# Reordering the attention-phase software pipeline on the Pool, Scalar, Vector and Tensor engines, with group picking moved one step later

A Trainium2 kernel in raw Bass, reviewed for correctness before it was run.

## The reference

~~~python
import numpy as np
import jax
import jax.numpy as jnp
def _softmax(x, axis=-1):
    return jax.nn.softmax(x, axis=axis)
def _gelu(x):
    return jax.nn.gelu(x, approximate=True)
def _silu(x):
    return jax.nn.silu(x)
def _sigmoid(x):
    return jax.nn.sigmoid(x)
def _layernorm(x, axis=-1, eps=1e-05):
    m = jnp.mean(x, axis=axis, keepdims=True)
    v = jnp.var(x, axis=axis, keepdims=True)
    return (x - m) / jnp.sqrt(v + eps)
def _scatter_add(tgt, idx, src, axis=0):
    return tgt.at[idx].add(src)
def _segment_sum(src, seg, n):
    return jax.ops.segment_sum(src, seg, n)
kernel_name = 'mk_seq_preln_d1_jaxref_r8_1fc711'
def setup_inputs(seed: int=0):
    np.random.seed(seed)
    _w = jnp.asarray
    def _L0_attn_setup():
        import jax, jax.numpy as jnp
        import numpy as np
        B, S, D_MODEL, D_K = (4, 256, 128, 1)
        D_QKV = D_MODEL * D_K
        MASK_NEG = -9000000000000000.0
        def _scaled_dot_product_attention(q, k, v):
            d_k = k.shape[-1]
            scores = jnp.einsum('bqd,bkd->bqk', q, k) / jnp.sqrt(jnp.float32(d_k))
            scores = jnp.triu(scores, k=0)
            scores = jnp.where(scores == 0, MASK_NEG, scores)
            attn = jax.nn.softmax(scores, axis=-1)
            return jnp.einsum('bqk,bkd->bqd', attn, v)
        key = jax.random.key(seed)
        kx, kw = jax.random.split(key)
        x = jax.random.normal(kx, (B, S, D_MODEL), dtype=jnp.float32)
        W = jax.random.normal(kw, (D_MODEL, 3 * D_QKV), dtype=jnp.float32) * (1.0 / np.sqrt(D_MODEL))
        return {'x': x, 'W': W}
    _L0_attn_in = _L0_attn_setup()
    def _L0_ffn_setup():
        import jax, jax.numpy as jnp
        import numpy as np
        D_MODEL = 128
        FFN_DIM = 256
        NUM_EXPERTS = 8
        NUM_GROUPS = 4
        EXPERTS_PER_GROUP = NUM_EXPERTS // NUM_GROUPS
        TOP_K = 2
        GROUPS_TOP_K = 1
        EPS = 1e-09
        def _topk_normalized(scores, k):
            vals, idx = jax.lax.top_k(scores, k)
            vals = vals / (jnp.sum(vals, axis=-1, keepdims=True) + EPS)
            return (vals, idx)
        key = jax.random.key(seed)
        ks = jax.random.split(key, 6)
        B, S = (2, 128)
        x = jax.random.normal(ks[0], (B, S, D_MODEL), dtype=jnp.float32)
        sd = 0.02
        macro_w = jax.random.normal(ks[1], (D_MODEL, NUM_GROUPS), dtype=jnp.float32) * sd
        micro_w = jax.random.normal(ks[2], (NUM_GROUPS, D_MODEL, EXPERTS_PER_GROUP), dtype=jnp.float32) * sd
        gate_w = jax.random.normal(ks[3], (NUM_EXPERTS, D_MODEL, FFN_DIM), dtype=jnp.float32) * sd
        up_w = jax.random.normal(ks[4], (NUM_EXPERTS, D_MODEL, FFN_DIM), dtype=jnp.float32) * sd
        down_w = jax.random.normal(ks[5], (NUM_EXPERTS, FFN_DIM, D_MODEL), dtype=jnp.float32) * sd
        return {'x': x, 'macro_w': macro_w, 'micro_w': micro_w, 'gate_w': gate_w, 'up_w': up_w, 'down_w': down_w}
    _L0_ffn_in = _L0_ffn_setup()
    _d = {'L0_attn_x': _L0_attn_in['x'], 'L0_attn_W': _L0_attn_in['W'], 'L0_ffn_macro_w': _L0_ffn_in['macro_w'], 'L0_ffn_micro_w': _L0_ffn_in['micro_w'], 'L0_ffn_gate_w': _L0_ffn_in['gate_w'], 'L0_ffn_up_w': _L0_ffn_in['up_w'], 'L0_ffn_down_w': _L0_ffn_in['down_w']}
    _x0 = _d['L0_attn_x']
    _d['L0_attn_x'] = jax.random.normal(jax.random.fold_in(jax.random.key(seed), 1), (16, 512, 128), dtype=_x0.dtype)
    del _x0
    return _d
def reference(L0_attn_x, L0_attn_W, L0_ffn_macro_w, L0_ffn_micro_w, L0_ffn_gate_w, L0_ffn_up_w, L0_ffn_down_w):
    def _L0_attn_ref(x, W):
        import jax, jax.numpy as jnp
        import numpy as np
        B, S, D_MODEL, D_K = (4, 256, 128, 1)
        D_QKV = D_MODEL * D_K
        MASK_NEG = -9000000000000000.0
        def _scaled_dot_product_attention(q, k, v):
            d_k = k.shape[-1]
            scores = jnp.einsum('bqd,bkd->bqk', q, k) / jnp.sqrt(jnp.float32(d_k))
            scores = jnp.triu(scores, k=0)
            scores = jnp.where(scores == 0, MASK_NEG, scores)
            attn = jax.nn.softmax(scores, axis=-1)
            return jnp.einsum('bqk,bkd->bqd', attn, v)
        qkv = jnp.einsum('bsd,df->bsf', x, W)
        q, k, v = jnp.split(qkv, 3, axis=-1)
        return _scaled_dot_product_attention(q, k, v)
    def _L0_ffn_ref(x, macro_w, micro_w, gate_w, up_w, down_w):
        import jax, jax.numpy as jnp
        import numpy as np
        D_MODEL = 128
        FFN_DIM = 256
        NUM_EXPERTS = 8
        NUM_GROUPS = 4
        EXPERTS_PER_GROUP = NUM_EXPERTS // NUM_GROUPS
        TOP_K = 2
        GROUPS_TOP_K = 1
        EPS = 1e-09
        def _topk_normalized(scores, k):
            vals, idx = jax.lax.top_k(scores, k)
            vals = vals / (jnp.sum(vals, axis=-1, keepdims=True) + EPS)
            return (vals, idx)
        B, S, D = x.shape
        T = B * S
        xf = x.reshape(T, D)
        macro_scores = jax.nn.sigmoid(xf @ macro_w)
        mv, mi = _topk_normalized(macro_scores, GROUPS_TOP_K)
        macro_full = jnp.sum(jax.nn.one_hot(mi, NUM_GROUPS, dtype=xf.dtype) * mv[..., None], axis=1)
        micro_scores = jax.nn.sigmoid(jnp.einsum('td,gde->tge', xf, micro_w))
        uv, ui = _topk_normalized(micro_scores, TOP_K)
        micro_full = jnp.sum(jax.nn.one_hot(ui, EXPERTS_PER_GROUP, dtype=xf.dtype) * uv[..., None], axis=2)
        w = (macro_full[:, :, None] * micro_full).reshape(T, NUM_EXPERTS)
        gate = jax.nn.silu(jnp.einsum('td,edf->tef', xf, gate_w))
        up = jnp.einsum('td,edf->tef', xf, up_w)
        h = gate * up
        out = jnp.einsum('te,tef,efd->td', w, h, down_w)
        return out.reshape(B, S, D)
    x = L0_attn_x
    x = x + _L0_attn_ref(_layernorm(x, axis=-1), L0_attn_W)
    x = x + _L0_ffn_ref(_layernorm(x, axis=-1), L0_ffn_macro_w, L0_ffn_micro_w, L0_ffn_gate_w, L0_ffn_up_w, L0_ffn_down_w)
    return x
_drawn_inputs = setup_inputs
def setup_inputs(seed=0):
    import zlib
    import numpy as np
    out = dict(_drawn_inputs(seed))
    spreads = {}
    factors = {'L0_ffn_macro_w': 8.0,
     'L0_ffn_micro_w': 8.0,
     'L0_ffn_gate_w': 8.0,
     'L0_ffn_up_w': 8.0,
     'L0_ffn_down_w': 8.0}
    for name, (base, spread) in spreads.items():
        noise = np.random.default_rng([zlib.crc32(name.encode()), seed]).standard_normal(out[name].shape)
        drawn = base * np.exp(spread * noise) if base else spread * noise
        out[name] = jnp.asarray(drawn.astype(out[name].dtype))
    for name, factor in factors.items():
        out[name] = (out[name] * factor).astype(out[name].dtype)
    return out
~~~

## The kernel before

This version passed the check below.

Parts that the change does not touch are left out, as marked.

~~~python
import concourse.bass as bass
from concourse import mybir
from contextlib import ExitStack
F32 = mybir.dt.float32
F32R = mybir.dt.float32r
BF16 = mybir.dt.bfloat16
F16 = mybir.dt.float16
I32 = mybir.dt.int32
ALU = mybir.AluOpType
ACT = mybir.ActivationFunctionType
AX = mybir.AxisListType
P = 128
class Turn:
    def __init__(self, ring, trip, off):
        self.ring, self.trip, self.off = ring, trip, off
        self.buf = off % ring
        self.number = off if isinstance(trip, int) else ring * trip + off
        self.round = off // ring if isinstance(trip, int) else trip + off // ring
    def __add__(self, d):
        return Turn(self.ring, self.trip, self.off + d)
    def __sub__(self, d):
        return self + -d
# ... lines 23 to 26 left out
def preln_attention_moe_kernel(nc, x_d, w_d, macro_d, micro_d, gate_d, up_d, down_d, out_d):
    B, S, D = x_d.shape
    NT = S // P
    T = B * S
    G, _, EPG = micro_d.shape
    F = gate_d.shape[2]
    EF = EPG * F
    NC = EF // P
    NL = G + G * EPG
    SCALE = 1.0 / float(D) ** 0.5
    MASKED = -2.0 ** 53
    ALL_MASKED = 1e14
    LN_EPS, TOP_EPS = 1e-5, 1e-9
    WIDTH = [S - P * i for i in range(NT)]
    OFF = [sum(WIDTH[:i]) for i in range(NT)]
    SW = sum(WIDTH)
    NEGMEAN, RSTD, WGT, TOKEN, RW = D, D + 1, D + 2, D + 4, D + 8
    REGION = T + P
    SLOTS = T // P + G - 1
    ROWS = G * REGION + (G - 1) * P
    R1 = 3
    R2 = 8
    STEPS = [list(range(-1, 6)), (2, 5), list(range(15, 20))]
    assert B == 16 and NT == 4 and R1 * 5 + 1 == B and SLOTS == 67
    scratch = nc.dram_tensor("sorted_rows", [ROWS, RW], F32).ap()
    ctx = ExitStack()
    with ctx:
        def sb(name, shape, dt=F32):
            return ctx.enter_context(nc.sbuf_tensor(name, shape, dt))
        def sem(name):
            return ctx.enter_context(nc.semaphore(name))
# ... lines 58 to 149 left out
        bank = [ctx.enter_context(nc.psum_tensor(f"bank{i}", [P, 512], F32)) for i in range(8)]
# ... lines 151 to 224 left out
        N_CONST = 9
        LN1, RES, X1, LN2, ROUTE, COUNT, RSTD1, RSTD2 = 4, 2, 14, 4, 15, 3, 4, 3
        TABLE = 12
# ... lines 228 to 304 left out
        def _(pool):
# ... lines 306 to 346 left out
                pool.wait_ge(rstd1, n.count(RSTD1, 1))
                nc.gpsimd.tensor_tensor(norm1s[n.buf][:, :, 1], vareps1[:, :], halfneg[:, :], ALU.pow).then_inc(rstd1, 1)
                pool.wait_ge(rstd1, n.count(RSTD1, 3))
                nc.gpsimd.tensor_tensor(norm1s[n.buf][:, :, 0], negmean1[:, :], norm1s[n.buf][:, :, 1],
                                        ALU.mult).then_inc(rstd1, 1)
            def deviations2(n):
                pool.wait_ge(x1_step, n.count(X1, X1))
                if n.has(1):
                    pool.wait_ge(rstd2, n.count(RSTD2, 0))
                end_waits(pool)
                nc.gpsimd.tensor_scalar(vareps2[:, :], meanvar2[:, :, 1], LN_EPS, None, ALU.add).then_inc(rstd2, 1)
                nc.gpsimd.tensor_scalar(row[n.buf][:, :, NEGMEAN], meanvar2[:, :, 0], -1.0, None, ALU.mult).then_inc(rstd2, 1)
                pool.wait_ge(rstd2, n.count(RSTD2, 1))
                nc.gpsimd.tensor_tensor(row[n.buf][:, :, RSTD], vareps2[:, :], halfneg[:, :], ALU.pow).then_inc(rstd2, 1)
            def scatter(n):
                pool.wait_ge(place_step, n.count(2, 2))
                pool.wait_ge(route, n.count(ROUTE, ROUTE))
                pool.wait_ge(tokens_noted, n.count(1, 1))
                pool.wait_ge(rstd2, n.count(RSTD2, RSTD2))
                end_waits(pool)
                for i in range(NT):
                    nc.gpsimd.indirect_dma_start(
                        out=scratch, out_offset=bass.IndirectOffsetOnAxis(ap=place[n.buf][:, i:i + 1], axis=0),
                        in_=row[n.buf][:, i, :], in_offset=None).then_inc(scattered[n.buf], 16)
            def residual(n):
                pool.wait_ge(masked_found, n.count(1, 1))
                pool.wait_ge(vt_done, n.count(1, 1))
                if n.has(R1):
                    pool.wait_ge(x1_step, (n - R1).count(X1, X1))
                nc.gpsimd.tensor_tensor(resid[n.buf][:, :, :], vtot[n.buf][:, None, :].to_broadcast([P, NT, D]),
                                        u512[n.buf][:, :, None].to_broadcast([P, NT, D]), ALU.mult).then_inc(resid_step, 1)
                pool.wait_ge(res_in[n.buf], n.round * 16 + 16)
                pool.wait_ge(resid_step, n.count(RES, 1))
                nc.gpsimd.tensor_tensor(resid[n.buf][:, :, :], resid[n.buf][:, :, :], xres[n.buf][:, :, :],
                                        ALU.add).then_inc(resid_step, 1)
            def count(n):
                pool.wait_ge(route, n.count(ROUTE, 7))
                pk = pick[n.buf]
                nc.gpsimd.tensor_tensor(pairs[:, :, :], pk[:, 0:2, :], pk[:, 2:4, :], ALU.add).then_inc(counted, 1)
                pool.wait_ge(counted, n.count(COUNT, 1))
                nc.gpsimd.tensor_tensor(four[:, :], pairs[:, 0, :], pairs[:, 1, :], ALU.add).then_inc(counted, 1)
                pool.wait_ge(counted, n.count(COUNT, 2))
                nc.gpsimd.tensor_tensor(carry[(n + 1).buf][:, :], carry[n.buf][:, :], four[:, :], ALU.add).then_inc(counted, 1)
            def token_numbers(n):
                if n.has(R1):
                    pool.wait_ge(scattered[n.buf], (n - R1).round * 16 * NT + 16 * NT)
                end_waits(pool)
                ids = row[n.buf][:, :, TOKEN].bitcast(I32)
                nc.gpsimd.tensor_scalar(ids, ids, float(R1 * S), None, ALU.add).then_inc(tokens_noted, 1)
            def step(k):
                if live(k, 3):
                    deviations2(k - 3)
                if live(k, 4):
                    count(k - 4)
                if live(k, 2):
                    residual(k - 2)
                if live(k, -1):
                    deviations1(k + 1)
                if live(k, 4):
                    scatter(k - 4)
                if live(k, 2):
                    token_numbers(k - 2)
            attention_steps(pool, step)
            def normalise(s):
                pool.wait_ge(rows_in[s.buf], s.round * 16 + 16)
                if s.has(R2):
                    pool.wait_ge(yT_ready, (s - R2).count(1, 1))
                end_waits(pool)
                rt = rowin[s.buf]
                nc.gpsimd.tensor_scalar(yn[s.buf][:, :], rt[:, 0:D], rt[:, NEGMEAN:NEGMEAN + 1], rt[:, RSTD:RSTD + 1],
                                        ALU.add, ALU.mult).then_inc(yn_done, 1)
            def send(s):
                pool.wait_ge(out_done, s.count(1, 1))
                end_waits(pool)
                nc.gpsimd.indirect_dma_start(
                    out=out_d.rearrange("b s d -> (b s) d"),
                    out_offset=bass.IndirectOffsetOnAxis(ap=rowin[s.buf][:, TOKEN:TOKEN + 1].bitcast(I32), axis=0),
                    in_=outb[s.buf][:, :], in_offset=None, bounds_check=T - 1, oob_is_err=False
                ).then_inc(out_sent[s.buf], 16)
            AHEAD = R2 // 2
            for s in range(AHEAD):
                normalise(Turn(R2, 0, s))
            for s in range(AHEAD):
                normalise(Turn(R2, 0, s + AHEAD))
                send(Turn(R2, 0, s))
            with pool.Fori(0, 7) as trip:
                for r in range(R2):
                    normalise(Turn(R2, trip, R2 + r))
                    send(Turn(R2, trip, AHEAD + r))
            for s in range(7 * R2 + AHEAD, SLOTS):
                if s + AHEAD < SLOTS:
                    normalise(Turn(R2, 0, s + AHEAD))
                send(Turn(R2, 0, s))
            for r in range(R2):
                pool.wait_ge(out_sent[r], 16 * ((SLOTS - 1 - r) // R2 + 1))
        @block.scalar
        def _(act):
            act.dma_start(wqkv[:, :], w_d).then_inc(w_in, 16)
            act.dma_start(wrout[:, 0:G], macro_d).then_inc(r_in, 16)
            act.dma_start(wrout[:, G:NL].rearrange("p (g e) -> p g e", e=EPG),
                          micro_d.rearrange("g p e -> p g e")).then_inc(r_in, 16)
            for v, dst in enumerate((wqT, wkT)):
                act.wait_ge(wT_ready, 1)
                nc.scalar.activation(dst[:, :], ps_z[:, v * D:(v + 1) * D], ACT.Copy).then_inc(wT_done, 1)
            act.wait_ge(wqk_ready, 1)
            nc.scalar.activation(wqk[:, :], ps_s[0][:, 0:D], ACT.Copy).then_inc(wqk_done, 1)
            def softmax_exp(n, i):
                act.wait_ge(s_masked, n.count(NT, i + 1))
                nc.scalar.activation(probs[n.buf][:, OFF[i]:OFF[i] + WIDTH[i]], negs[i % 2][:, 0:WIDTH[i]], ACT.Exp,
                                     bias=negmax[n.buf][:, i:i + 1], scale=-1.0,
                                     accum_out=psums[n.buf][:, i:i + 1]).then_inc(p_done, 1)
            def copy_probsT(n, m):
                act.wait_ge(pT_ready, n.count(NT, m + 1))
                w = S - m * P
                nc.scalar.activation(probsT[m][:, 0:w], ps_pt[m % 2][:, 0:w], ACT.Copy).then_inc(pT_done, 1)
            def copy_x2T(n):
                act.wait_ge(x2T_ready, n.count(1, 1))
                nc.scalar.activation(x2T[:, :], ps_tr[:, :], ACT.Copy).then_inc(x2T_done, 1)
            def exp_logits(n):
                act.wait_ge(log_ready, n.count(1, 1))
                if n.has(1):
                    act.wait_ge(route, (n - 1).count(ROUTE, 1))
                nc.scalar.activation(elog[:, :, :], ps_log, ACT.Exp, scale=-1.0).then_inc(exp_done, 1)
            def copy_zT(n):
                act.wait_ge(z_ready, n.count(1, 1))
                nc.scalar.activation(zT[:, :], ps_z[:, :], ACT.Copy).then_inc(z_done, 1)
            def copy_xT(n):
                act.wait_ge(xT_ready, n.count(1, 1))
                nc.scalar.activation(xnT[n.buf][:, :], ps_tr[:, :], ACT.Copy,
                                     accum_out=xsum[n.buf][:, :]).then_inc(xT_done, 1)
            def copy_vtot(n):
                act.wait_ge(vt_ready, n.count(1, 1))
                if n.has(R1):
                    act.wait_ge(resid_step, (n - R1).count(RES, RES))
                nc.scalar.activation(vtot[n.buf][:, :], ps_vtot, ACT.Copy).then_inc(vt_done, 1)
            def upper_weights(g):
                act.wait_ge(e_in[g], 16 * 3)
                nc.scalar.activation(wguh[:, g, :], wgu[:, g, :], ACT.Copy).then_inc(wh_done, 1)
                nc.scalar.activation(wds[:, g, :, 0, :], wd[:, g, :, :], ACT.Copy).then_inc(wh_done, 1)
            def norm1(n):
                act.wait_ge(rstd1, n.count(RSTD1, RSTD1))
                if n.has(R1):
                    act.wait_ge(z_ready, (n - R1).count(1, 1))
                for i in range(NT):
                    nc.scalar.activation(xn[n.buf][:, i, :], xin[n.buf][:, i, :], ACT.Identity,
                                         bias=norm1s[n.buf][:, i, 0:1], scale=norm1s[n.buf][:, i, 1:2]).then_inc(ln1_norm, 1)
            def copy_q(n):
                act.wait_ge(q_ready, n.count(1, 1))
                nc.scalar.activation(qT[n.buf][:, :], ps_o[:, :], ACT.Copy).then_inc(q_done, 1)
            def step(k):
                if isinstance(k.trip, int) and k.off == 0:
                    upper_weights(0)
                if isinstance(k.trip, int) and k.off == B + 2:
                    upper_weights(2)
                    upper_weights(3)
                if live(k, 2):
                    copy_probsT(k - 2, 0)
                    copy_probsT(k - 2, 1)
                    copy_probsT(k - 2, 2)
                if live(k, 1):
                    softmax_exp(k - 1, 0)
                if live(k, 2):
                    copy_probsT(k - 2, 3)
                if live(k, 3):
                    copy_x2T(k - 3)
                if live(k, 2):
                    copy_zT(k - 2)
                if live(k, 0):
                    norm1(k)
                if live(k, 1):
                    softmax_exp(k - 1, 1)
                    softmax_exp(k - 1, 2)
                if live(k, 3):
                    exp_logits(k - 3)
                if live(k, 0):
                    copy_xT(k)
                if live(k, 1):
                    softmax_exp(k - 1, 3)
                    copy_vtot(k - 1)
                if live(k, 0):
                    copy_q(k)
                if isinstance(k.trip, int) and k.off == 0:
                    upper_weights(1)
            attention_steps(act, step)
            act.wait_ge(consts, N_CONST)
            nc.scalar.activation(silu_first[:, :], ones[:, 0:1], ACT.Silu)
            def step2(s):
                if slot_live(s, -1):
                    n = s + 1
                    act.wait_ge(yT_ready, n.count(1, 1))
                    if n.has(2):
                        act.wait_ge(u_ready, (n - 2).count(1, 1))
                    nc.scalar.activation(yh[n.buf % 2][:, :], ps_y[:, 0:P], ACT.Copy).then_inc(yh_done, 1)
                if slot_live(s, 0):
                    act.wait_ge(g_ready, s.count(1, 1))
                    if s.has(2):
                        act.wait_ge(h_done, (s - 2).count(EPG, EPG))
                    nc.scalar.activation(act_g[s.buf % 2][:, :], ps_g[s.buf % 2][:, :], ACT.Silu).then_inc(silu_done, 1)
                if slot_live(s, 1):
                    n = s - 1
                    act.wait_ge(hT_ready, n.count(1, 1))
                    if n.has(2):
                        act.wait_ge(y_ready, (n - 2).count(1, 1))
                    nc.scalar.activation(hh[n.buf % 2][:, :], ps_ht[:, :], ACT.Copy).then_inc(hh_done, 1)
            expert_steps(act, step2)
        @block.vector
        def _(dve):
            def place_rows(n):
                dve.wait_ge(pos_ready, n.count(1, 1))
                nc.vector.tensor_tensor(posm[:, :, :], ps_pos, pick[n.buf][:, :, :], ALU.mult).then_inc(place_step, 1)
                yield
                dve.wait_ge(place_step, n.count(2, 1))
                with nc.allow_low_precision(reason="whole numbers below 2**24, summed in float32"):
                    nc.vector.tensor_reduce(out=place[n.buf][:, :], in_=posm[:, :, :], op=ALU.add,
                                            axis=AX.X).then_inc(place_step, 1)
                yield
            def mask_scores(n, i):
                dve.wait_ge(s_ready, n.count(NT, i + 1))
                w = WIDTH[i]
                nc.vector.tensor_scalar(zmask[i % 2][:, 0:w], ps_s[i % 2][:, 0:w], 0.0, MASKED, ALU.is_equal,
                                        ALU.mult).then_inc(zero_found, 1)
                yield
                dve.wait_ge(zero_found, n.count(NT, i + 1))
                if n.has(1) or i >= 2:
                    dve.wait_ge(p_done, n.count(NT, i - 1))
                end_waits(dve)
                nc.vector.tensor_tensor_reduce(out=negs[i % 2][:, 0:w], in0=ps_s[i % 2][:, 0:w],
                                               in1=zmask[i % 2][:, 0:w], scale=-SCALE, scalar=3.0e38,
                                               op0=ALU.add, op1=ALU.min,
                                               accum_out=negmax[n.buf][:, i:i + 1]).then_inc(s_masked, 1)
                yield
            def find_masked(n):
                dve.wait_ge(s_masked, n.count(NT, NT))
                if n.has(R1):
# ... lines 581 to 583 left out
                yield
            def stats1(n):
                dve.wait_ge(x_in[n.buf], n.round * 16 + 16)
                if n.has(1):
# ... lines 588 to 598 left out
            def norm2(n):
# ... lines 600 to 602 left out
                for i in range(NT):
                    nc.vector.tensor_scalar(xn2[n.buf][:, i, :], row[n.buf][:, i, 0:D], row[n.buf][:, i, NEGMEAN:NEGMEAN + 1],
                                            row[n.buf][:, i, RSTD:RSTD + 1], ALU.add, ALU.mult).then_inc(ln2_norm, 1)
                    yield
            def new_x(n):
                dve.wait_ge(p_done, n.count(NT, NT))
                nc.vector.reciprocal(rsum[:, :], psums[n.buf][:, :]).then_inc(x1_step, 1)
# ... lines 610 to 635 left out
            def routed(n, done):
                dve.wait_ge(route, n.count(ROUTE, done))
            def pick_group(n):
                def after(done):
                    routed(n, done)
# ... lines 641 to 648 left out
                yield
                after(3)
                nc.vector.tensor_tensor(istop[:, :, :], sig[:, :, 0:G], top[:, :, None].to_broadcast([P, NT, G]),
                                        ALU.is_equal).then_inc(route, 1)
                yield
                after(4)
                nc.vector.tensor_tensor(rank[:, :, :], istop[:, :, :], prefer[:, :, :], ALU.mult).then_inc(route, 1)
                yield
                after(5)
                nc.vector.tensor_reduce(out=toprank[:, :], in_=rank[:, :, :], op=ALU.max, axis=AX.X).then_inc(route, 1)
                yield
                after(6)
                nc.vector.tensor_tensor(pick[n.buf][:, :, :], rank[:, :, :],
                                        toprank[:, :, None].to_broadcast([P, NT, G]), ALU.is_equal).then_inc(route, 1)
                yield
            def pick_experts(n):
                def after(done):
                    routed(n, done)
                after(7)
                nc.vector.tensor_tensor(micro[:, :, :, :], sig[:, :, G:NL].rearrange("p i (g e) -> p i g e", e=EPG),
                                        pick[n.buf][:, :, :, None].to_broadcast([P, NT, G, EPG]),
                                        ALU.mult).then_inc(route, 1)
                nc.vector.tensor_scalar(tope[:, :], top[:, :], TOP_EPS, None, ALU.add).then_inc(route, 1)
                yield
                after(9)
                nc.vector.tensor_reduce(out=msel[:, :, :], in_=micro[:, :, :, :].rearrange("p i g e -> p i e g"),
                                        op=ALU.add, axis=AX.X).then_inc(route, 1)
                yield
                after(10)
                nc.vector.tensor_tensor(msum[:, :], msel[:, :, 0], msel[:, :, 1], ALU.add).then_inc(route, 1)
                yield
                after(11)
                nc.vector.scalar_tensor_tensor(out=wden[:, :], in0=msum[:, :], scalar=TOP_EPS, in1=tope[:, :],
                                               op0=ALU.add, op1=ALU.mult).then_inc(route, 1)
                yield
                after(12)
                nc.vector.reciprocal(wrec[:, :], wden[:, :]).then_inc(route, 1)
                yield
                after(13)
                nc.vector.tensor_tensor(wtop[:, :], wrec[:, :], top[:, :], ALU.mult).then_inc(route, 1)
                yield
                after(14)
                nc.vector.tensor_tensor(row[n.buf][:, :, WGT:WGT + EPG], msel[:, :, :],
                                        wtop[:, :, None].to_broadcast([P, NT, EPG]), ALU.mult).then_inc(route, 1)
                yield
            def lower_weights(g):
                dve.wait_ge(wh_done, 2 * g + 1)
                nc.vector.tensor_tensor(wgul[:, g, :], wgu[:, g, :], wguh[:, g, :].bitcast(F32),
                                        ALU.subtract).then_inc(wl_done, 1)
                dve.wait_ge(wh_done, 2 * g + 2)
                nc.vector.tensor_tensor(wds[:, g, :, 1, :], wd[:, g, :, :], wds[:, g, :, 0, :].bitcast(F32),
                                        ALU.subtract).then_inc(wl_done, 1)
            ORDER = "s w s w s w s w 0 w p w 0 w p m m m m e s s s s 1 1 2 x x 2 x x x x 3 r x r x 3 r x r x x x r x x r u r"
            def step(k):
                kinds = {"p": (4, lambda: place_rows(k - 4)), "m": (3, lambda: norm2(k - 3)),
                         "u": (1, lambda: find_masked(k - 1)), "s": (-1, lambda: stats1(k + 1)), "r": (3, lambda: pick_group(k - 3)), "w": (4, lambda: pick_experts(k - 4)), "x": (2, lambda: new_x(k - 2))}
                for i in range(NT):
                    kinds[str(i)] = (1, lambda i=i: mask_scores(k - 1, i))
                going = {c: make() for c, (late, make) in kinds.items() if live(k, late)}
                for c in ORDER.split():
                    if c in going:
                        next(going[c], None)
                    if c == "e" and isinstance(k.trip, int) and k.off == B + 2:
                        lower_weights(2)
                        lower_weights(3)
                if isinstance(k.trip, int) and k.off == 0:
                    lower_weights(0)
                    lower_weights(1)
            dve.wait_ge(consts, N_CONST)
            attention_steps(dve, step)
            def after(done):
                dve.wait_ge(table, done)
            dve.wait_ge(end_ready, 1)
            nc.vector.tensor_copy(padat[:, :], ps_end[0:1, :]).then_inc(table, 1)
            nc.vector.tensor_copy(ends[:, :], ps_end[0:1, :]).then_inc(table, 1)
            after(2)
            nc.vector.tensor_tensor(tilehit[:, :, :], tileat[:, :, :], ends[:, :, None].to_broadcast([1, G, T // P]),
                                    ALU.is_lt).then_inc(table, 1)
            after(3)
            nc.vector.tensor_reduce(out=tiles[:, :], in_=tilehit[:, :, :], op=ALU.add, axis=AX.X).then_inc(table, 1)
            after(4)
            nc.vector.tensor_scalar(skip[:, :], tiles[:, :], -float(P), float(REGION), ALU.mult, ALU.add).then_inc(table, 1)
            nc.vector.tensor_tensor_scan(out=tcum[:, :], data0=ones[0:1, 0:G], data1=tiles[:, :], initial=0.0,
                                         op0=ALU.mult, op1=ALU.add).then_inc(table, 1)
            after(6)
            nc.vector.tensor_tensor(past[:, :, :], slotno[:, :, :], tcum[:, :, None].to_broadcast([1, G, SLOTS]),
                                    ALU.is_ge).then_inc(table, 1)
            after(7)
            nc.vector.tensor_tensor(pastskip[:, :, :], past[:, :, :], skip[:, :, None].to_broadcast([1, G, SLOTS]),
                                    ALU.mult).then_inc(table, 1)
            nc.vector.tensor_reduce(out=grp_f[:, :], in_=past[:, :, :].rearrange("p g s -> p s g"), op=ALU.add,
                                    axis=AX.X).then_inc(table, 1)
            after(9)
            nc.vector.tensor_scalar(slot_group[:, :], grp_f[:, :], float(G - 1), None, ALU.min).then_inc(table, 1)
            nc.vector.tensor_reduce(out=rowsum[:, :], in_=pastskip[:, :, :].rearrange("p g s -> p s g"), op=ALU.add,
                                    axis=AX.X).then_inc(table, 1)
            after(11)
            nc.vector.scalar_tensor_tensor(out=slot_row[:, :], in0=slotno[:, 0, :], scalar=float(P), in1=rowsum[:, :],
                                           op0=ALU.mult, op1=ALU.add).then_inc(table, 1)
            def step2(s):
                if slot_live(s, -1):
                    n = s + 1
                    dve.wait_ge(yh_done, n.count(1, 1))
                    nc.vector.tensor_tensor(yl[n.buf % 2][:, :], ps_y[:, 0:P], yh[n.buf % 2][:, :].bitcast(F32),
                                            ALU.subtract).then_inc(yl_done, 1)
                if slot_live(s, 0):
                    dve.wait_ge(silu_done, s.count(1, 1))
                    dve.wait_ge(u_ready, s.count(1, 1))
# ... lines 757 to 778 left out
        def _(pe):
# ... lines 780 to 786 left out
            pe.wait_ge(r_in, 32)
            def positions(n):
                pe.wait_ge(route, n.count(ROUTE, 7))
                if n.has(1):
# ... lines 791 to 828 left out
            def transpose_x2(n):
                pe.wait_ge(ln2_norm, n.count(LN2, LN2))
                if live(n, -2):
                    pe.wait_ge(xT_done, (n + 2).count(1, 1))
                elif n.has(1):
                    pe.wait_ge(x2T_done, n.count(1, 0))
                for i in range(NT):
                    last = nc.tensor.transpose(ps_tr[:, i * P:(i + 1) * P], xn2[n.buf][:, i, :], ident[:, :])
                last.then_inc(x2T_ready, 1)
            def logits(n):
                pe.wait_ge(x2T_done, n.count(1, 1))
                if n.has(1):
                    pe.wait_ge(place_step, (n - 1).count(2, 1))
                else:
                    pe.wait_ge(vt_done, (n + 1).count(1, 1))
                for i in range(NT):
                    last = nc.tensor.matmul(ps_log[:, i, :], x2T[:, i * P:(i + 1) * P], wrout[:, :],
                                            start=True, stop=True)
                last.then_inc(log_ready, 1)
            def transpose_x(n):
                pe.wait_ge(ln1_norm, n.count(LN1, LN1))
                if n.has(3):
                    pe.wait_ge(x2T_done, (n - 3).count(1, 1))
                elif n.has(1):
                    pe.wait_ge(xT_done, n.count(1, 0))
                for i in range(NT):
                    last = nc.tensor.transpose(ps_tr[:, i * P:(i + 1) * P], xn[n.buf][:, i, :], ident[:, :])
                last.then_inc(xT_ready, 1)
            def queries(n):
                pe.wait_ge(xT_done, n.count(1, 1))
                if n.has(2):
                    pe.wait_ge(x1_step, (n - 2).count(X1, 2 + NT))
                elif n.has(1):
                    pe.wait_ge(q_done, n.count(1, 0))
                nc.tensor.matmul(ps_o[:, :], wqk[:, :], xnT[n.buf][:, :], start=True, stop=True).then_inc(q_ready, 1)
            def value_total(n):
                if n.has(2):
                    pe.wait_ge(exp_done, (n - 2).count(1, 1))
                nc.tensor.matmul(ps_vtot, xsum[n.buf][:, 0:1].to_broadcast([P, P]), wqkv[:, 2 * D:3 * D],
                                 start=True, stop=True).then_inc(vt_ready, 1)
            def attend(n):
                pe.wait_ge(z_done, n.count(1, 1))
                if live(n, -1):
                    pe.wait_ge(q_done, (n + 1).count(1, 1))
                else:
                    pe.wait_ge(x1_step, (n - 1).count(X1, 2 + NT))
                for i in range(NT):
                    last = nc.tensor.matmul(ps_o[:, i * D:(i + 1) * D], zT[:, i * P:(i + 1) * P],
                                            wqkv[:, 2 * D:3 * D], start=True, stop=True)
                last.then_inc(o_ready, 1)
            def step(k):
                if live(k, 2):
                    transpose_probs(k - 2, 0)
                if live(k, 1):
                    scores(k - 1, 0)
                if live(k, 4):
                    positions(k - 4)
                if live(k, 2):
                    transpose_probs(k - 2, 1)
                    weigh(k - 2, 0)
                    transpose_probs(k - 2, 2)
                    transpose_probs(k - 2, 3)
                    weigh(k - 2, 1)
                if live(k, 1):
                    scores(k - 1, 1)
                if live(k, 2):
                    weigh(k - 2, 2)
                    weigh(k - 2, 3)
                if live(k, 3):
                    transpose_x2(k - 3)
                if live(k, 1):
                    scores(k - 1, 2)
                if live(k, 2):
                    attend(k - 2)
                if live(k, 3):
                    logits(k - 3)
                if live(k, 0):
                    transpose_x(k)
                if live(k, 1):
                    scores(k - 1, 3)
                    value_total(k - 1)
                if live(k, 0):
                    queries(k)
            attention_steps(pe, step)
            pe.wait_ge(counted, B * COUNT)
            pe.wait_ge(place_step, 2 * B)
            nc.tensor.matmul(ps_end, ones[:, :], carry[B % R1][:, :], start=True, stop=True).then_inc(end_ready, 1)
            pe.wait_ge(wl_done, 2 * G)
            pe.wait_ge(table, TABLE)
            def group_of(s):
                return pe.value_load(slot_group[0:1, bass.ds(s.number, 1)], min_val=0, max_val=G - 1)
            def split_matmul(out, hi, lo, whi, wlo, start, stop):
                nc.tensor.matmul(out, hi, whi, start=start, stop=False)
                nc.tensor.matmul(out, hi, wlo, start=False, stop=False)
                return nc.tensor.matmul(out, lo, whi, start=False, stop=stop)
            loaded = {}
            def step2(s):
                if slot_live(s, 0):
                    g = loaded[isinstance(s.trip, int), s.off] = group_of(s)
                if slot_live(s, -1):
                    n = s + 1
                    pe.wait_ge(yn_done, n.count(1, 1))
                    if n.has(1):
                        pe.wait_ge(yl_done, n.count(1, 0))
                    nc.tensor.transpose(ps_y[:, 0:P], yn[n.buf][:, :], ident[:, :]).then_inc(yT_ready, 1)
                if slot_live(s, 0):
                    b = s.buf % 2
                    pe.wait_ge(yl_done, s.count(1, 1))
                    if s.has(2):
                        pe.wait_ge(silu_done, (s - 2).count(1, 1))
                    split_matmul(ps_g[b][:, :], yh[b][:, :], yl[b][:, :],
                                 wguh[:, bass.ds(g, 1), 0:EF].rearrange("p g f -> p (g f)"),
                                 wgul[:, bass.ds(g, 1), 0:EF].rearrange("p g f -> p (g f)"),
                                 True, True).then_inc(g_ready, 1)
                if slot_live(s, 2):
                    here = isinstance(s.trip, int), s.off - 2
                    gd = loaded[here] if here in loaded else group_of(s - 2)
                if slot_live(s, 1):
                    n = s - 1
                    pe.wait_ge(h_done, n.count(EPG, EPG))
                    if n.has(1):
                        pe.wait_ge(hl_done, n.count(1, 0))
                    for c in range(NC):
                        last = nc.tensor.transpose(ps_ht[:, c * P:(c + 1) * P], hid[n.buf % 2][:, c * P:(c + 1) * P],
                                                   ident[:, :])
                    last.then_inc(hT_ready, 1)
                if slot_live(s, 0):
                    if s.has(2):
                        pe.wait_ge(h_done, (s - 2).count(EPG, EPG))
                    split_matmul(ps_u[b][:, :], yh[b][:, :], yl[b][:, :],
                                 wguh[:, bass.ds(g, 1), EF:2 * EF].rearrange("p g f -> p (g f)"),
                                 wgul[:, bass.ds(g, 1), EF:2 * EF].rearrange("p g f -> p (g f)"),
                                 True, True).then_inc(u_ready, 1)
                if slot_live(s, 2):
# ... lines 963 to 976 left out
_INS = ['L0_attn_x', 'L0_attn_W', 'L0_ffn_macro_w', 'L0_ffn_micro_w', 'L0_ffn_gate_w', 'L0_ffn_up_w', 'L0_ffn_down_w']
_OUTS = [((16, 512, 128), 'float32')]
def kernel(**inputs):
# ... lines 980 to 985 left out
    for name in _INS:
        a = _np.ascontiguousarray(inputs[name])
        arrays[f"in_{name}_dram"] = a
        args.append(nc.dram_tensor(f"in_{name}_dram", a.shape, _mybir.dt.from_np(a.dtype), kind="ExternalInput").ap())
    for i, (shape, dtype) in enumerate(_OUTS):
        dt = _mybir.dt.from_np(_np.dtype(dtype))
        args.append(nc.dram_tensor(f"out_{i}_dram", shape, dt, kind="ExternalOutput").ap())
# ... lines 993 to 997 left out
~~~

## The change

The change rebalances one step of the attention pipeline. `pick_group` moves from lateness 3 to lateness 4, so the routing chain no longer sits at the tail of the Vector engine's step. The logits and their exponential go to the end of the Tensor and Scalar steps, and the x2 transposes, position matmuls and copies are placed where their inputs should already be ready. `count` joins `scatter` on Pool, and the `ORDER` string interleaves the routing with the statistics, masking and residual work.

~~~diff
--- before.py
+++ after.py
@@ -395,15 +395,14 @@
                 nc.gpsimd.tensor_scalar(ids, ids, float(R1 * S), None, ALU.add).then_inc(tokens_noted, 1)
             def step(k):
                 if live(k, 3):
                     deviations2(k - 3)
-                if live(k, 4):
-                    count(k - 4)
                 if live(k, 2):
                     residual(k - 2)
                 if live(k, -1):
                     deviations1(k + 1)
                 if live(k, 4):
+                    count(k - 4)
                     scatter(k - 4)
                 if live(k, 2):
                     token_numbers(k - 2)
             attention_steps(pool, step)
@@ -506,26 +505,26 @@
                 if live(k, 1):
                     softmax_exp(k - 1, 0)
                 if live(k, 2):
                     copy_probsT(k - 2, 3)
-                if live(k, 3):
-                    copy_x2T(k - 3)
-                if live(k, 2):
                     copy_zT(k - 2)
                 if live(k, 0):
                     norm1(k)
                 if live(k, 1):
                     softmax_exp(k - 1, 1)
+                if live(k, 3):
+                    copy_x2T(k - 3)
+                if live(k, 1):
                     softmax_exp(k - 1, 2)
-                if live(k, 3):
-                    exp_logits(k - 3)
                 if live(k, 0):
                     copy_xT(k)
                 if live(k, 1):
+                    copy_vtot(k - 1)
                     softmax_exp(k - 1, 3)
-                    copy_vtot(k - 1)
                 if live(k, 0):
                     copy_q(k)
+                if live(k, 3):
+                    exp_logits(k - 3)
                 if isinstance(k.trip, int) and k.off == 0:
                     upper_weights(1)
             attention_steps(act, step)
             act.wait_ge(consts, N_CONST)
@@ -697,12 +696,12 @@
                                         ALU.subtract).then_inc(wl_done, 1)
                 dve.wait_ge(wh_done, 2 * g + 2)
                 nc.vector.tensor_tensor(wds[:, g, :, 1, :], wd[:, g, :, :], wds[:, g, :, 0, :].bitcast(F32),
                                         ALU.subtract).then_inc(wl_done, 1)
-            ORDER = "s w s w s w s w 0 w p w 0 w p m m m m e s s s s 1 1 2 x x 2 x x x x 3 r x r x 3 r x r x x x r x x r u r"
+            ORDER = "r s r s r s r s r 0 r s s 0 r s s w m w m w m w m e 1 w p 1 w p 2 w x x 2 x x x x 3 x x 3 x x u x x x x"
             def step(k):
                 kinds = {"p": (4, lambda: place_rows(k - 4)), "m": (3, lambda: norm2(k - 3)),
-                         "u": (1, lambda: find_masked(k - 1)), "s": (-1, lambda: stats1(k + 1)), "r": (3, lambda: pick_group(k - 3)), "w": (4, lambda: pick_experts(k - 4)), "x": (2, lambda: new_x(k - 2))}
+                         "u": (1, lambda: find_masked(k - 1)), "s": (-1, lambda: stats1(k + 1)), "r": (4, lambda: pick_group(k - 4)), "w": (4, lambda: pick_experts(k - 4)), "x": (2, lambda: new_x(k - 2))}
                 for i in range(NT):
                     kinds[str(i)] = (1, lambda i=i: mask_scores(k - 1, i))
                 going = {c: make() for c, (late, make) in kinds.items() if live(k, late)}
                 for c in ORDER.split():
@@ -880,34 +879,34 @@
                 if live(k, 2):
                     transpose_probs(k - 2, 0)
                 if live(k, 1):
                     scores(k - 1, 0)
-                if live(k, 4):
-                    positions(k - 4)
                 if live(k, 2):
                     transpose_probs(k - 2, 1)
                     weigh(k - 2, 0)
                     transpose_probs(k - 2, 2)
                     transpose_probs(k - 2, 3)
                     weigh(k - 2, 1)
+                if live(k, 4):
+                    positions(k - 4)
                 if live(k, 1):
                     scores(k - 1, 1)
                 if live(k, 2):
                     weigh(k - 2, 2)
                     weigh(k - 2, 3)
-                if live(k, 3):
-                    transpose_x2(k - 3)
                 if live(k, 1):
                     scores(k - 1, 2)
                 if live(k, 2):
                     attend(k - 2)
                 if live(k, 3):
-                    logits(k - 3)
-                if live(k, 0):
-                    transpose_x(k)
+                    transpose_x2(k - 3)
                 if live(k, 1):
                     scores(k - 1, 3)
                     value_total(k - 1)
+                if live(k, 0):
+                    transpose_x(k)
+                if live(k, 3):
+                    logits(k - 3)
                 if live(k, 0):
                     queries(k)
             attention_steps(pe, step)
             pe.wait_ge(counted, B * COUNT)
~~~

## The check

The check is the build for the chip, then a run in the instruction-level simulator with its race detector on. The run must end, and the outputs must be finite and agree with the reference within bounds. The ways it can end:

A. it passes
B. a data race: two accesses to the same memory (SBUF, PSUM or DRAM) that nothing orders, a PSUM bank conflict among them
C. a semaphore race: a wait that different increments can meet, or an increment or clear that is not ordered with a wait and can change what the wait sees
D. deadlock or hang: instructions wait on each other for ever, whether the build finds the cycle, the simulator stops, or the run times out
E. NaN or inf turns up in an output or on the way
F. wrong values: finite, but they differ from the reference by more than the check allows
G. a read of memory that was never written or still holds another tile's data, or an access out of bounds
H. the build refuses the kernel: no space, an operand or instruction that the hardware rules do not allow, or a check of the builder such as low-precision accumulation
I. the chip stops the program with an error

## The review, before the run

**Generator segments in `ORDER`.** A missing letter would drop instructions. The new string holds 7 `r`, 8 `s`, 7 `w`, 4 `m`, 2 `p`, 14 `x`, 1 `u` and two of each digit, exactly as before. `pick_experts` has seven visible segments and gets seven. `w` still follows the seventh `r`, so `after(7)` can be met. Safe.

**`pick_group` at k-4.** `exp_logits(k-3)` now ends the Scalar step, and its group is picked at the start of the next Vector step. `exp_logits(n)` waits for `(n - 1).count(ROUTE, 1)`, which that same early `r` supplies. `sig`, `top` and `rank` have Vector-only writers in order. `count(k-4)` and `positions(k-4)` wait for `route` 7 in the same step, and neither feeds `r`. Safe.

**`ps_tr`.** `transpose_x2(k-3)` still precedes `transpose_x(k)`. The waits on `xT_done` for n+2 and on `x2T_done` for n-3 still name the previous reader. Safe.

**`x2T`.** `logits(n-1)` precedes `transpose_x2(n)` on the Tensor engine, and `copy_x2T(n)` waits for the latter. Safe.

**`ps_o`.** `attend(k-2)` then `queries(k)` keep their order and their waits. Safe.

**`ps_vtot` in the early steps.** `value_total(1)` has no wait of its own. `attend(0)` before it waits for `z_done`, which the Scalar engine raises after `copy_vtot(0)`. Ordered.

**`ps_log`, `ps_pos`, `ps_vtot`.** This place deserves the least trust. Their waits hand one PSUM area around in a fixed order, which suggests a shared bank, although the allocation is not shown. `logits` waits for `place_step` (or, for the first turn, `vt_done` of n+1). `value_total` waits for `exp_done`:

`if n.has(2): pe.wait_ge(exp_done, (n - 2).count(1, 1))`

In step k, `value_total(k - 1)` therefore needs `exp_logits(k-3)`. The old Tensor order put `logits(k - 3)` before `value_total(k - 1)`, so this could be met. The new order is `scores(k-1,3)`, `value_total(k-1)`, `transpose_x(k)`, `logits(k-3)`, `queries(k)`. The wait is unchanged.

With numbers, take k = 3 in the static prologue (`range(-1, 6)`):

- The Tensor engine reaches `value_total(2)`. `has(2)` holds, so it waits for `exp_done >= 1`.
- Only `exp_logits` raises `exp_done`. `exp_logits(0)` is the first, and it waits for `log_ready >= 1`.
- Only `logits` raises `log_ready`. `logits(0)` sits after `value_total(2)` in the same Tensor stream, which is stopped at its wait.

This is a cycle whatever the timing. The Scalar engine makes a second one: it stops at `copy_xT(3)`, whose `xT_ready` comes from `transpose_x(3)`, also behind the blocked wait. `exp_logits(0)` is later still in that stream. Vector then stalls at the next step's `pick_group(0)`, and Pool follows. The Trainium skill's page on TensorE says only weight loads are pulled ahead while matmuls stay in program order, so no reordering rescues `logits(0)`.

Steps -1 to 2 contain no lateness-3 work, so `has(2)` is false for every `value_total` there and they complete. No race was found in them that would be reported earlier.

Deleting the wait would not be a repair. `logits(k-3)` would then follow `value_total(k-1)` with nothing waiting for `copy_vtot(k-1)`: its `x2T_done` precedes that copy on Scalar. If the regions share a bank, the Scalar read and Tensor write could collide. The handover must be rebuilt for the new order: `logits(n)` waits for `vt_done` of n+2 while that turn exists, `positions` must not overwrite logits still being read, and `value_total` waits for the previous user in the new sequence.

**Numerics, shapes, dtypes.** No operand, shape or immediate changes. Nothing new.

Chances: A 2%, B 3%, C 1%, D 92%, E 0.5%, F 0.5%, G 0.5%, H 0.3%, I 0.2%.

Forecast: D.

## The result

The version deadlocked.

~~~text
DeadlockException: Deadlock detected!
simulate(): machine quiescent with 23 timeline(s) still parked — deadlock:
  core 0 I-130: parked on SemWait { wait: SyncWait { sync_type: semaphore, id: 145, ant_name: Some("resid_step"), wait_mode: sem_ge_reg, wait_value: None, wait_reg: Some("SP_tmp_127") }, receive_overhead_ns: 0 }
  core 0 I-1550: parked on DeviceAcquire { device: Engine { engine: Activation, component: WAIT_STAGE }, role: OTHER, parts: DeviceParts { mask: 65535, mode: 0 } }
  core 0 I-1550: parked on SemWait { wait: SyncWait { sync_type: semaphore, id: 129, ant_name: Some("xT_ready"), wait_mode: sem_ge_imm, wait_value: Some(4), wait_reg: None }, receive_overhead_ns: 8 }
  core 0 I-1552: parked on DeviceAcquire { device: Engine { engine: Activation, component: WAIT_STAGE }, role: OTHER, parts: DeviceParts { mask: 65535, mode: 0 } }
  core 0 I-1554: parked on DeviceAcquire { device: Engine { engine: Activation, component: WAIT_STAGE }, role: OTHER, parts: DeviceParts { mask: 65535, mode: 0 } }
  core 0 I-1556: parked on DeviceAcquire { device: Engine { engine: Activation, component: WAIT_STAGE }, role: OTHER, parts: DeviceParts { mask: 65535, mode: 0 } }
  core 0 I-1558: parked on DeviceAcquire { device: Engine { engine: Activation, component: WAIT_STAGE }, role: OTHER, parts: DeviceParts { mask: 65535, mode: 0 } }
  core 0 I-1560: parked on DeviceAcquire { device: Engine { engine: Activation, component: WAIT_STAGE }, role: OTHER, parts: DeviceParts { mask: 65535, mode: 0 } }
  core 0 I-1562: parked on DeviceAcquire { device: Engine { engine: Activation, component: WAIT_STAGE }, role: OTHER, parts: DeviceParts { mask: 65535, mode: 0 } }
  core 0 I-1564: parked on DeviceAcquire { device: Engine { engine: Activation, component: WAIT_STAGE }, role: OTHER, parts: DeviceParts { mask: 65535, mode: 0 } }
  core 0 I-1568: parked on DeviceAcquire { device: Engine { engine: Activation, component: ISSUE_QUEUE }, role: OTHER, parts: DeviceParts { mask: 65535, mode: 0 } }
  core 0 I-2349: parked on SemWait { wait: SyncWait { sync_type: semaphore, id: 151, ant_name: Some("exp_done"), wait_mode: sem_ge_imm, wait_value: Some(1), wait_reg: None }, receive_overhead_ns: 7 }
  core 0 I-2351: parked on DeviceAcquire { device: Engine { engine: DVE, component: WAIT_STAGE }, role: OTHER, parts: DeviceParts { mask: 65535, mode: 0 } }
  core 0 I-3910: parked on DeviceAcquire { device: Engine { engine: PE, component: WAIT_STAGE }, role: OTHER, parts: DeviceParts { mask: 65535, mode: 0 } }
[cut]
~~~

## The repair

A later version passed the same check. Against the failing version:

~~~diff
--- before.py
+++ after.py
@@ -830,22 +830,22 @@
                 if live(n, -2):
                     pe.wait_ge(xT_done, (n + 2).count(1, 1))
                 elif n.has(1):
                     pe.wait_ge(x2T_done, n.count(1, 0))
                 for i in range(NT):
                     last = nc.tensor.transpose(ps_tr[:, i * P:(i + 1) * P], xn2[n.buf][:, i, :], ident[:, :])
                 last.then_inc(x2T_ready, 1)
             def logits(n):
                 pe.wait_ge(x2T_done, n.count(1, 1))
-                if n.has(1):
+                if live(n, -2):
+                    pe.wait_ge(vt_done, (n + 2).count(1, 1))
+                else:
                     pe.wait_ge(place_step, (n - 1).count(2, 1))
-                else:
-                    pe.wait_ge(vt_done, (n + 1).count(1, 1))
                 for i in range(NT):
                     last = nc.tensor.matmul(ps_log[:, i, :], x2T[:, i * P:(i + 1) * P], wrout[:, :],
                                             start=True, stop=True)
                 last.then_inc(log_ready, 1)
             def transpose_x(n):
                 pe.wait_ge(ln1_norm, n.count(LN1, LN1))
                 if n.has(3):
                     pe.wait_ge(x2T_done, (n - 3).count(1, 1))
                 elif n.has(1):
@@ -855,20 +855,20 @@
                 last.then_inc(xT_ready, 1)
             def queries(n):
                 pe.wait_ge(xT_done, n.count(1, 1))
                 if n.has(2):
                     pe.wait_ge(x1_step, (n - 2).count(X1, 2 + NT))
                 elif n.has(1):
                     pe.wait_ge(q_done, n.count(1, 0))
                 nc.tensor.matmul(ps_o[:, :], wqk[:, :], xnT[n.buf][:, :], start=True, stop=True).then_inc(q_ready, 1)
             def value_total(n):
-                if n.has(2):
-                    pe.wait_ge(exp_done, (n - 2).count(1, 1))
+                if n.has(3):
+                    pe.wait_ge(place_step, (n - 3).count(2, 1))
                 nc.tensor.matmul(ps_vtot, xsum[n.buf][:, 0:1].to_broadcast([P, P]), wqkv[:, 2 * D:3 * D],
                                  start=True, stop=True).then_inc(vt_ready, 1)
             def attend(n):
                 pe.wait_ge(z_done, n.count(1, 1))
                 if live(n, -1):
                     pe.wait_ge(q_done, (n + 1).count(1, 1))
                 else:
                     pe.wait_ge(x1_step, (n - 1).count(X1, 2 + NT))
                 for i in range(NT):
~~~

## Which parts matter

Each of these was run through the same check:

- only the part of the repair at lines 839 to 842 (from `if n.has(1):`) of the failing version: deadlocked, as before
- only the part of the repair at lines 864 to 865 (from `if n.has(2):`) of the failing version: failed with a data race ("PsumBankConflict: PSUM bank conflict (core 0): Activation READ(bank7) and the earlier PE WRITE(bank7) both use PSUM bank 7, partitions 0-31, and nothing orders them: the earlier instruction is PE instruction #93 and engine Activation is only synchronized with PE instructions through #89. Two engines may not access one 2048-byte PSUM bank within the same 32-partition quadrant at the same time, reads included and whether or not their bytes overlap (here partitions 0-127 on PE and 0-127 on Activation): the bank is one single-ported RAM per partition and the")

## Why

The deadlock comes from one unchanged wait left behind by a changed order. In the Tensor engine's `step`, the new code puts `value_total(k - 1)` first, then `transpose_x(k)`, then `logits(k - 3)`. `value_total` still holds `if n.has(2): pe.wait_ge(exp_done, (n - 2).count(1, 1))`, which at step k means turn k-3.

Take k = 3, the first step where both functions run with a wait.

- **Tensor stream:** `value_total(2)`, then `transpose_x(3)`, then `logits(0)`. `value_total(2)` waits for `exp_done` >= 1.
- **Scalar stream:** `copy_xT(3)`, then `copy_vtot(2)`, and last `exp_logits(0)`. Only `exp_logits` raises `exp_done`.
- `exp_logits(0)` waits for `log_ready` from `logits(0)`, which lies behind the blocked `value_total(2)`. That closes one cycle.
- `exp_logits(0)` also lies behind `copy_xT(3)`, which waits for `xT_ready` from `transpose_x(3)`, again behind `value_total(2)`. That closes a second.

The old Tensor order had `logits(k - 3)` before `value_total(k - 1)`, and the old Scalar order had `exp_logits(k - 3)` before `copy_xT(k)`, so the wait could be met.

The tool's lines fit. An Activation instruction is parked on `xT_ready` with value 4, which is the fourth `transpose_x`, turn 3. I-2349 is parked on `exp_done` with value 1. Its line names no engine. Its number stands beside I-2351, which waits for the DVE's stage, so it is probably Vector at `pick_group(0)` in step 4, a consequence of the cycle. The Tensor engine's own semaphore wait does not appear before the cut. Only I-3910, queued for the PE wait stage, shows that engine held up. The `resid_step` wait, through a register named `SP_tmp_127`, sits in code that is left out and looks like a consequence too.

The repair has two parts, and the runs show that both are needed.

1. **`value_total`** now waits for `place_step` of n-3, so at step k for `place_rows(k-4)`. Its producer chain is `positions(k-4)`, earlier in the same Tensor step, and `pick_group(k-4)`, fed by the previous step's logits. Nothing in it lies behind `value_total`. This part removes the cycle. The run with only the `logits` part still deadlocked.
2. **`logits`** now waits for `vt_done` of n+2, so for `copy_vtot(k-1)`, while that turn is live, and otherwise for the preceding `place_step`. Without it, `logits(k-3)` may write while `copy_vtot(k-1)` still reads. The run with only the `value_total` part failed with that kind of access pair: an Activation read against a PE write in bank 7. The PE write is #93 and Activation is ordered only through #89. A gap of four fits four `logits` matmuls following the transposes that `copy_xT` waits for, but the trip is not counted out here.

Together they rebuild the handover for the new order: `positions`, `value_total`, `logits`, then `positions` again. The last link needed no edit, because `positions(n)` waits for `route` 7, which depends on `exp_logits(n)`. This is a cure: the repaired version passed with the race detector on.

The new `ORDER`, the lateness of `pick_group`, the move of `count` and the place of `copy_x2T` are not in the cycle, and the repair leaves them alone. Returning the two engines to the old order of logits, exponential and value total might also remove it (not run).

## On a chip

Yes, it would hang on a chip: the Tensor and Scalar engines each stop at a semaphore that only an instruction behind a stopped wait can raise, whatever the timing. This rests on the code and on the Trainium skill's "Debugging Trainium Hangs", which names unsatisfiable semaphore waits as a cause of hangs; "TensorE: Matmul & The Clock Gate" adds that only weight loads are pulled ahead, so `logits(0)` could not overtake. No chip run is shown.

## The review in hindsight

The review was right, in letter and cause. The deciding step was to set the unchanged wait `if n.has(2): pe.wait_ge(exp_done, (n - 2).count(1, 1))` against the new Tensor order and put in k = 3, the first step where `has(2)` holds. It then followed `exp_done` back to `logits(0)`, later in the same stream, and found the second cycle through `copy_xT(3)`, whose `xT_ready` wait the tool printed.

Its warning that removing the wait would leave `logits` unordered against `copy_vtot` matches the run with only the `value_total` part, which hit a conflict in bank 7. The waits it proposed for `logits` and `value_total` agree with the repair.

One small flaw: it listed protecting the logits from `positions` among the things to rebuild. That order was already there through `pe.wait_ge(route, n.count(ROUTE, 7))`, and the repair did not touch it.

## What to carry to other kernels

When calls are reordered inside a software-pipelined step, take each semaphore wait in the step, also in calls whose own lines did not move (`value_total` is one here), and find its producer in the new order of every engine; if the producer's chain passes through anything later in the waiter's own stream, the program cannot proceed. Test this at the first step where the wait becomes active. Where waits hand one PSUM bank from user to user, list the users in the new order and check that each is ordered after every reader of the use just before it: here, mending one link alone gave a deadlock or a bank conflict.
